# A change to a kernel

A Trainium2 kernel in raw Bass. Each change is traced through the code before it is run; then its result is given, and at the end why.

## The inputs

From the reference program:

~~~python
kernel_name = 'mk_conv_seq_d4_conv_nchw128_r2_a26876'
~~~

The reference program's inputs, by name, type and shape:

~~~text
x: float32 [4, 64, 32, 32]
L0_conv_w1: float32 [64, 64]
L0_conv_b1: float32 [64]
L0_conv_w2: float32 [64, 64]
L0_conv_b2: float32 [64]
L0_conv_w3: float32 [64, 64]
L0_conv_b3: float32 [64]
L0_conv_wd1: float32 [64, 64]
L0_conv_bd1: float32 [64]
L0_conv_wd2: float32 [64, 64]
L0_conv_bd2: float32 [64]
L0_conv_alpha: float32 []
L1_conv_w1: float32 [64, 64, 3, 3]
L1_conv_alpha1: float32 [1]
L1_conv_gamma1: float32 [64]
L1_conv_beta1: float32 [64]
L1_conv_w2: float32 [64, 64, 3, 3]
L1_conv_alpha2: float32 [1]
L1_conv_gamma2: float32 [64]
L1_conv_beta2: float32 [64]
L2_conv_w1: float32 [64, 64, 3, 3]
L2_conv_w2: float32 [64, 64, 3, 3]
L2_conv_gamma1: float32 [64]
L2_conv_beta1: float32 [64]
L2_conv_mean1: float32 [64]
L2_conv_var1: float32 [64]
L2_conv_gamma2: float32 [64]
L2_conv_beta2: float32 [64]
L2_conv_mean2: float32 [64]
L2_conv_var2: float32 [64]
L3_conv_w1: float32 [16, 64]
L3_conv_g1: float32 [16]
L3_conv_b1: float32 [16]
L3_conv_x_min: float32 [16, 4]
L3_conv_x_max: float32 [16, 4]
L3_conv_y_min: float32 [16, 4]
L3_conv_y_max: float32 [16, 4]
L3_conv_g2: float32 [64]
L3_conv_b2: float32 [64]
~~~

## The kernel

This version passes the check below. Parts that the changes do not touch are left out, as marked.

~~~python
from contextlib import ExitStack
import concourse.bass as bass
from concourse import mybir
F32 = mybir.dt.float32
BF16 = mybir.dt.bfloat16
F32R = mybir.dt.float32r
ALU = mybir.AluOpType
ACT = mybir.ActivationFunctionType
AX = mybir.AxisListType
NB, C, H, W = 4, 64, 32, 32
S2 = W // 2
HW = H * W
HALF = H * S2
JT = HW // 128
PITCH = S2 + 1
PAD = 1 + (H + 2) * PITCH + 1
OC, BOX = 16, 4
EPS = 1e-5
MAGIC = 12582912.0
QN, QP = -4.0, 3.0
LEVELS = 15.0
LSQ_G = float((C * C * 9 * QP) ** -0.5)
(P_B1, P_B2, P_B3, P_BD1, P_BD2, P_ALPHA, P_LA, P_L1G, P_L1B, P_L2G, P_L2B, P_L2M, P_L2V, P_G1, P_BT1,
 P_G2, P_BT2, P_XMAX, P_XMIN, P_YMAX, P_YMIN, P_W1) = (
    0, 1, 2, 3, 4, 5, 6, 8, 10, 12, 14, 16, 18, 20, 21, 22, 38, 54, 118, 182, 246, 310)
P_COLS = 326
K_ID, K_AVG2, K_AVG8, K_AVGQ, K_IR, K_IR1, K_JW, K_JW1, K_MASK = 0, 128, 256, 384, 512, 544, 576, 608, 640
K_COLS = 644
WA_COLS = 640
NA, NBW = 384, 192
WARM = 10
RELU_DVE = (0, 8)
D_AFTER = 5
H_BANK, HT_BANK, AVG_BANK = 6, 4, 5
BANKS = ((6, 4, 5, 0), (7, 1, 2, 3))
LAG = 2
def c_after(b):
    return 2
def b_after(b):
    return 1 if b == 0 else 0
def attention_uses():
    uses = [("C", 0), ("B", 0)]
    for b in range(NB):
        for t in range(JT):
            uses.append(("S", b * JT + t))
            if b == 0 and t == 0:
                uses.append(("D", 0))
            if b + 1 < NB and t in (b_after(b), c_after(b), D_AFTER):
                uses.append(({b_after(b): "B", c_after(b): "C", D_AFTER: "D"}[t], b + 1))
    return uses
def build(nc, x, wa, wconv, par, cst, out):
    uses = attention_uses()
    by_act, by_dve = [], []
    for n, (kind, _) in enumerate(uses):
        by_act.append((by_act[-1] if by_act else 0) + (kind != "D"))
        by_dve.append((by_dve[-1] if by_dve else 0) + (kind == "D"))
    act_after = {u: by_act[n] for n, u in enumerate(uses)}
    slot_of = {u: n % 3 for n, u in enumerate(uses)}
    with ExitStack() as ctx:
        def sb(name, shape, dt=F32):
            return ctx.enter_context(nc.sbuf_tensor(name, [128] + shape, dt))
        def sem(name):
            return ctx.enter_context(nc.semaphore(name))
        def sems(name, n):
            return [sem(f"{name}{i}") for i in range(n)]
        parm = sb("parm", [P_COLS])
        consts = sb("consts", [K_COLS])
        ident_bf = sb("ident_bf", [128], BF16)
        wq = sb("wq", [4, 6, 128], F32R)
        img = sb("img", [2, NB, PAD], F32R)
        spin = sb("spin", [512], BF16)
        y1 = sb("y1", [NB, HALF])
        box_t = sb("box_t", [3, C * H])
        rows_w = sb("rows_w", [OC, BOX * H])
# ... lines 75 to 79 left out
        nb2 = sb("nb2", [1])
        bd = sb("bd", [1])
# ... lines 82 to 111 left out
        def sa(name, shape, dt=F32):
            return att.enter_context(nc.sbuf_tensor(name, [128] + shape, dt))
        xd = sa("xd", [NB, HALF])
        b32 = sa("b32", [2, HW])
        c32 = sa("c32", [2, HALF])
        d32 = sa("d32", [2, JT, C])
        dz = sa("dz", [4, C])
        probs = sa("probs", [3, HW])
        nmax = sa("nmax", [NB * JT])
        zsum = sa("zsum", [NB * JT])
        rz = sa("rz", [NB * JT])
        wbc = sa("wbc", [256])
        wdd = sa("wdd", [WA_COLS - 256])
        wds = sa("wds", [128])
        wval = sa("wval", [C])
        b3b = sa("b3b", [128])
        brow = sa("brow", [C])
        att.close()
        cols_blk = sb("cols_blk", [C, NB, W])
        y2 = sb("y2", [NB, HALF])
        y3 = sb("y3", [NB, HALF])
        tmp = sb("tmp", [2, HALF])
        tmpo = sb("tmpo", [2, HALF])
        x15 = sb("x15", [NB, HALF])
        q_in = sb("q_in", [2, HALF], BF16)
        xi = sb("xi", [NB, HALF], BF16)
        hs = sb("hs", [HALF])
        hblk = sb("hblk", [OC, 128])
        edge_buf = [rows_w[:].rearrange("q o n -> q (o n)")] + [box_t[:, i, :] for i in range(3)]
        xf, fo, ts = (box_t[:, i, :].rearrange("q (o n) -> q o n", o=OC) for i in range(3))
        ps = ctx.enter_context(nc.psum_tensor("ps", [128, 8, 512], F32))
        def slot(u):
            n = slot_of[u]
            return ps[:, 2 * n:2 * n + 2, :].rearrange("q a n -> q (a n)")
        y_of = (y1, y2, y3)
        def image(part, b, kh=1, ds=0, q=slice(0, 128)):
            first = 1 + PITCH * kh + ds
            return img[q, part, b, first:first + H * PITCH].rearrange("q (r s) -> q r s", s=PITCH)[:, :, 0:S2]
        def as_rows(t):
            return t.rearrange("q (r s) -> q r s", s=S2)
        x_in = sems("x_in", NB)
        par_in, wa_in, cst_in, wconv_in = (sem(n) for n in ("par_in", "wa_in", "cst_in", "wconv_in"))
        w_sum, w_fold, w_val, biases = (sem(n) for n in ("w_sum", "w_fold", "w_val", "biases"))
        warm_zero, b_first = sem("warm_zero"), sem("b_first")
        wdd_in, edge_sum, edge_clip = sem("wdd_in"), sem("edge_sum"), sem("edge_clip")
        act_step, d_done = sem("act_step"), sem("d_done")
        bc_ready, d_ready, s_ready = sem("bc_ready"), sem("d_ready"), sem("s_ready")
        max_ready, rz_ready, dz_ready, pv_done = sem("max_ready"), sem("rz_ready"), sem("dz_ready"), sem("pv_done")
# ... lines 160 to 179 left out
            "f_stat", "f_avg", "f_sqr", "f_vavg", "f_ve", "f_sqrt", "f_bias", "f_scale", "f_add", "f_out"))
        chain = sem("dve_chain")
        pchain = sem("pool_chain")
        stored, f_out_dve = sem("stored"), sem("f_out_dve")
        warm = spin[:]
        block = ctx.enter_context(nc.Block())
        @block.sync
        def _(sp):
            sp.dma_start(xd[:, 0, :], x[:, 0:HALF]).then_inc(x_in[0], 16)
            sp.dma_start(xd[:, 1, :], x[:, HALF:2 * HALF]).then_inc(x_in[1], 16)
            sp.dma_start(consts[:], cst).then_inc(cst_in, 16)
            for b in range(2, NB):
                sp.dma_start(xd[:, b, :], x[:, b * HALF:(b + 1) * HALF]).then_inc(x_in[b], 16)
            sp.dma_start(wraw[:].rearrange("q k n -> q (k n)"), wconv).then_inc(wconv_in, 16)
            for g in range(4):
                by_dve_relu = sum(o < 4 * (g + 1) for o in RELU_DVE)
                sp.wait_ge(f_out, 4 * (g + 1) - by_dve_relu)
                sp.wait_ge(f_out_dve, by_dve_relu)
                sp.dma_start(out[:, 512 * g:512 * (g + 1)],
                             fo[:, 4 * g:4 * g + 4, :].rearrange("q o n -> q (o n)")).then_inc(stored, 16)
            sp.wait_ge(stored, 64)
        @block.tensor
        def _(pe):
            mm = nc.tensor.matmul
            pe.wait_ge(warm_zero, 1)
            for _ in range(WARM):
                mm(ps[:, 6, :], warm[:, 0:128], warm, start=True, stop=True)
            def wait_slot(n):
                if n >= 3:
                    if uses[n - 3][0] == "D":
                        pe.wait_ge(d_done, by_dve[n - 3])
                    else:
                        pe.wait_ge(act_step, by_act[n - 3])
                        if n == 4:
                            pe.wait_ge(b_first, 1)
            def project(n, kind, b):
                pe.wait_ge(x_in[b], 16)
                wait_slot(n)
                o = slot((kind, b))
                if kind == "C":
                    mm(o[:, 0:HALF], wbc[:, 128:256], xd[:, b, :], start=True, stop=True).then_inc(bc_ready, 1)
                    return
                if kind == "D" and b == 0:
                    pe.wait_ge(w_val, 1)
                if kind == "D":
                    for i in range(JT // 2):
                        for p in range(2):
                            q = slice(64 * p, 64 * p + 64)
                            last = mm(o[:, 512 * p + 64 * i:512 * p + 64 * i + 64],
                                      xd[q, b, 128 * i:128 * i + 128], wval[q, :], start=True, stop=True)
                    last.then_inc(d_ready, 1)
                    return
                for p in range(2):
                    q = slice(64 * p, 64 * p + 64)
                    last = mm(o[:, 512 * p:512 * p + 512], wbc[q, 0:128], xd[q, b, :], start=True, stop=True)
                last.then_inc(bc_ready, 1)
            def scores(n, g):
                b, t = divmod(g, JT)
                if g == 0:
                    pe.wait_ge(act_step, 1)
                    pe.wait_ge(b_first, 1)
                elif g == JT // 2:
                    pe.wait_ge(act_step, 2)
                elif t == 0:
                    pe.wait_ge(act_step, act_after[("B", b)])
                    pe.wait_ge(act_step, act_after[("C", b)])
                wait_slot(n)
                o = slot(("S", g))
                j = slice(128 * t, 128 * t + 128)
                for p in range(2):
                    q = slice(64 * p, 64 * p + 64)
                    last = mm(o[:, 512 * p:512 * p + 512], b32[q, b % 2, j], c32[q, b % 2, :], start=True, stop=True)
                last.then_inc(s_ready, 1)
            def values(g):
                b, t = divmod(g, JT)
                y = ps[:, 6 + b % 2, :]
                if t == 0:
                    if b >= 2:
                        pe.wait_ge(gen[0], b - 1)
                    mm(y, wds[:], xd[:, b, :], start=True, stop=False)
                pe.wait_ge(dz_ready, g + 1)
                for p in range(2):
                    last = mm(y[64 * p:64 * p + 64, :], dz[:, g % 4, :], probs[:, g % 3, 512 * p:512 * p + 512],
                              start=False, stop=t == JT - 1)
                last.then_inc(pv_done, 1)
            pe.wait_ge(wa_in, 16)
            for n, (kind, i) in enumerate(uses):
                if kind == "S":
                    scores(n, i)
                    if i == 0:
                        pe.wait_ge(w_sum, 2)
                        mm(ps[:, 7, 0:64], wdd[0:64, 0:128], wds[0:64, 0:64], start=True, stop=True)
                        mm(ps[:, 7, 64:128], b3b[0:64, :], wds[0:64, 0:64], start=True, stop=True).then_inc(w_fold, 1)
                    if i >= LAG:
                        values(i - LAG)
                else:
                    project(n, kind, i)
            def arrived(k, b, part):
                if k == 3:
                    pe.wait_ge(q_ready, b + 1)
                else:
                    pe.wait_ge((hi_done, lo_done)[part], NB * k + b + 1)
            def main_taps(k, b, part, begin=True):
                arrived(k, b, part)
                for kh in range(3):
                    mm(ps[:, BANKS[k % 2][b], :], wq[:, k, kh, :], image(part, b, kh),
                       start=begin and part == kh == 0, stop=False)
            def side_taps(k, even, odd, begin=False, stop=False):
                n, down = (3, 0) if k < 2 else (2, 1)
                last = (1 if k < 3 else 0, n - 1)
                for part in range(last[0] + 1):
                    for a in range(n):
                        end = stop and (part, a) == last
                        o = mm(ps[:, BANKS[k % 2][odd], :], wq[64:128, k, 3 + a, :],
                               image(part, odd, a + down, -1, slice(64, 128)),
                               start=begin and part == a == 0, stop=end)
                        e = mm(ps[:, BANKS[k % 2][even], :], wq[0:64, k, 3 + a, :],
                               image(part, even, a, 1, slice(0, 64)), start=False, stop=end)
                done = conv_done[k] if stop else sides_done
                o.then_inc(done, 1)
                e.then_inc(done, 1)
            swaps = [0]
            def swap_images():
                swaps[0] += 2
                pe.wait_ge(sides_done, swaps[0])
            def convolve(k, b, begin=True):
                main_taps(k, b, 0, begin)
                main_taps(k, b, 1, begin)
            def convolve_rest(k):
                side_taps(k, 0, 1)
                convolve(k, 2)
                swap_images()
                side_taps(k, 1, 0, stop=True)
                arrived(k, 3, 0)
                arrived(k, 3, 1)
                side_taps(k, 2, 3, begin=True)
                convolve(k, 3, begin=False)
                swap_images()
                side_taps(k, 3, 2, stop=True)
            def keep_busy(n, bank):
                for _ in range(n):
                    mm(ps[:, bank, :], ident_bf[:], spin[:], start=True, stop=True)
            def average(k):
                spare = BANKS[1 - k][3]
                keep_busy(4, spare)
                pe.wait_ge(bn_mv[k], 1)
                mm(ps[:, BANKS[1 - k][0], 0:2], consts[:, K_AVG2:K_AVG2 + 128], mv[:, k, :],
                   start=True, stop=True).then_inc(bn_avg[k], 1)
                keep_busy((9, 15)[k], spare)
            pe.wait_ge(wq_ready[0], 5)
# ... lines 330 to 335 left out
            values(NB * JT - 1)
            pe.wait_ge(act_step, act_after[("S", NB * JT - 1)])
            convolve(0, 1)
            convolve_rest(0)
# ... lines 340 to 357 left out
            def residual(b, s):
                col = xi[:, b, :].rearrange("q (r s) -> q r s", s=S2)[:, :, s]
                pick = ident_bf[:].rearrange("q (p o x) -> q p o x", p=2, x=BOX)
                for x_ in range(BOX):
                    last = mm(ps[32 * x_:32 * x_ + 32, BANKS[1][b], 32 * s:32 * s + 32], col, pick[:, :, :, x_],
                              start=True, stop=True)
                return last
            def bottleneck(b):
                pe.wait_ge(xi_ready, b + 1)
                for i in range(3):
                    last = mm(ps[32 * b:32 * b + 32, H_BANK, :], wp[:, i, :], xi[:, b, :], start=i == 0, stop=i == 2)
                return last
            def residuals(b, h):
                for s in range(8 * h, 8 * h + 8):
                    last = residual(b, s)
                last.then_inc(xt_ready, 1)
# ... lines 374 to 387 left out
            pe.wait_ge(h_mv, 1)
            mm(ps[:, AVG_BANK, 0:2], consts[:, K_AVG8:K_AVG8 + 128], hmv[:], start=True, stop=True).then_inc(h_avg, 1)
            keep_busy(3, BANKS[0][3])
            pe.wait_ge(h_var, 1)
            mm(ps[:, HT_BANK, 0:1], consts[:, K_AVG8:K_AVG8 + 128], h_v[:], start=True, stop=True).then_inc(h_vavg, 1)
            residuals(2, 0)
            residuals(2, 1)
# ... lines 395 to 407 left out
            def box_rows(g):
                pe.wait_ge(xf_ready, g + 1)
                for o in range(4 * g, 4 * g + 4):
                    last = mm(ps[:, BANKS[1][g], 128 * (o % 4):128 * (o % 4) + 128], hblk[:, o, :], rows_w[:, o, :],
                              start=True, stop=True)
                last.then_inc(t_ready, 1)
            def box_columns(g):
                pe.wait_ge(ts_act, g + 1)
                for o in range(4 * g, 4 * g + 4):
                    for x_ in range(BOX):
                        last = mm(ps[32 * x_:32 * x_ + 32, BANKS[0][g], 128 * (o % 4):128 * (o % 4) + 128],
                                  ts[:, o, 32 * x_:32 * x_ + 32],
                                  cols_blk[:, BOX * o + x_].rearrange("q b j -> q (b j)"), start=True, stop=True)
                last.then_inc(f_ready, 1)
            box_rows(0)
# ... lines 423 to 430 left out
            avg, means, variances = consts[:, K_AVGQ:K_AVGQ + 128], ps[:, BANKS[1][0], 0:OC], ps[:, BANKS[1][1], 0:OC]
            mm(means, avg, st2[:, :, 1], start=True, stop=False)
            mm(means, avg, st2[:, :, 4], start=False, stop=True).then_inc(f_avg, 1)
            mm(variances, avg, st2[:, :, 2], start=True, stop=False)
            mm(variances, avg, st2[:, :, 5], start=False, stop=False)
            pe.wait_ge(f_sqr, 1)
            mm(variances, avg, f_sq[:, :, 0], start=False, stop=False)
            mm(variances, avg, f_sq[:, :, 1], start=False, stop=True).then_inc(f_vavg, 1)
        @block.scalar
        def _(act):
            act.dma_start(wbc[:], wa[:, 0:256]).then_inc(wa_in, 16)
            act.dma_start(parm[:], par).then_inc(par_in, 16)
            act.dma_start(wdd[:], wa[:, 256:WA_COLS]).then_inc(wdd_in, 16)
            def run(o, i, f, **kw):
                return nc.scalar.activation(o, i, f, **kw)
            def b_out(b):
                act.wait_ge(bc_ready, 2 * b + 1)
                run(b32[:, b % 2, :], slot(("B", b)), ACT.Identity, bias=parm[:, P_B1:P_B1 + 1]).then_inc(act_step, 1)
            def c_out(b):
                act.wait_ge(bc_ready, 2 * b + 2)
                run(c32[:, b % 2, :], slot(("C", b))[:, 0:HALF], ACT.Identity, bias=nb2[:], scale=-1.0)\
                    .then_inc(act_step, 1)
            def exponentials(g):
                act.wait_ge(max_ready, g + 1)
                if g >= 3:
                    act.wait_ge(pv_done, g - 2)
                run(probs[:, g % 3, :], slot(("S", g)), ACT.Exp, bias=nmax[:, g:g + 1], scale=-1.0,
                    accum_out=zsum[:, g:g + 1]).then_inc(act_step, 1)
            def image_out(k, b, src, func, **kw):
                run(image(0, b), as_rows(src), func, **kw).then_inc(hi_done, 1)
                run(y_of[k][:, b, :], src, func, **kw).then_inc(gen[k], 1)
            def block0_out(b):
                act.wait_ge(pv_done, JT * (b + 1))
                image_out(0, b, ps[:, 6 + b % 2, :], ACT.Identity, bias=bd[:])
            act.wait_ge(warm_zero, 1)
            run(zsum[:, 0:1], warm[:, 0:1], ACT.Exp)
            act.wait_ge(par_in, 16)
            act.wait_ge(biases, 2)
            act.wait_ge(bc_ready, 1)
            run(c32[:, 0, :], slot(("C", 0))[:, 0:HALF], ACT.Identity, bias=nb2[:], scale=-1.0).then_inc(act_step, 1)
            act.wait_ge(bc_ready, 2)
            run(b32[:, 0, HALF:HW], slot(("B", 0))[:, HALF:HW], ACT.Identity, bias=parm[:, P_B1:P_B1 + 1])\
                .then_inc(act_step, 1)
            for kind, i in uses:
                if kind != "S":
                    continue
                b, t = divmod(i, JT)
                exponentials(i)
                if b + 1 < NB:
                    if t == b_after(b):
                        b_out(b + 1)
                    if t == c_after(b):
                        c_out(b + 1)
                if t == 4 and b >= 1:
                    block0_out(b - 1)
                if i == NB * JT - 3:
                    act.wait_ge(wconv_in, 16)
                    run(wraw[:, 2:4, 0:512], wraw[:, 2:4, 0:512], ACT.Tanh).then_inc(tanh_done, 1)
            block0_out(NB - 1)
            act.wait_ge(ev_var, 1)
            run(ev_rstd[:], ev_var_r[:], ACT.Sqrt).then_inc(ev_sqrt, 1)
            act.wait_ge(bn_var[0], 1)
            run(bn_rstd[:, 0:1], bn_recip[:, 0:1], ACT.Sqrt).then_inc(bn_sqrt[0], 1)
            act.wait_ge(bn_ready[0], 2)
            for b in range(NB):
                image_out(1, b, ps[:, BANKS[0][b], :], ACT.Relu, bias=bn_b[:, 0:1], scale=bn_a[:, 0:1])
            act.wait_ge(cols_ready, 1)
            for b in range(NB):
                run(cols_blk[:, :, b, :], box_t[:, 2, :].rearrange("q (k j) -> q k j", j=W), ACT.Copy,
                    scale=consts[:, K_MASK + b:K_MASK + b + 1]).then_inc(cols_placed, 1)
            act.wait_ge(bn_var[1], 1)
            run(bn_rstd[:, 1:2], bn_recip[:, 1:2], ACT.Sqrt).then_inc(bn_sqrt[1], 1)
            act.wait_ge(bn_ready[1], 2)
            act.wait_ge(ev_ready, 1)
            def inner(b):
                act.wait_ge(conv_done[2], b + 1)
                if b < 2:
                    act.wait_ge(gen[2], b + 3)
                else:
                    act.wait_ge(q_ready, b - 1)
                run(tmp[:, b % 2, :], ps[:, BANKS[0][b], :], ACT.Relu, bias=ev_bias[:, 0:1], scale=ev_scale[:, 0:1])\
                    .then_inc(q_relu, 1)
            def outer_out(b):
                act.wait_ge(sum_ready, b + 1)
                image_out(2, b, tmp[:, b % 2, :], ACT.Relu, bias=bn_b[:, 1:2])
            def scaled(b):
                act.wait_ge(gen[2], b + 1)
                run(x15[:, b, :], y3[:, b, :], ACT.Identity, bias=ev_bias[:, 1:2], scale=LEVELS)\
                    .then_inc(x15_ready, 1)
# ... lines 520 to 531 left out
            def x_out(b):
                act.wait_ge(xt_ready, 2 * (b + 1))
                run(xf[:, :, 32 * b:32 * b + 32], ps[:, BANKS[1][b], :].rearrange("q (j o) -> q o j", o=OC), ACT.Copy,
                    scale=1.0 / LEVELS).then_inc(xf_ready, 1)
            def rows_out(g):
                act.wait_ge(t_ready, g + 1)
                run(ts[:, 4 * g:4 * g + 4, :].rearrange("q o n -> q (o n)"), ps[:, BANKS[1][g], :], ACT.Copy)\
                    .then_inc(ts_act, 1)
            x_out(0)
            x_out(1)
            act.wait_ge(h_ve, 1)
            run(h_rstd[:], h_recip[:], ACT.Sqrt).then_inc(h_sqrt, 1)
            act.wait_ge(h_ab, 2)
            run(hs[:].rearrange("q (s r) -> q r s", r=H), ps[:, H_BANK, :].rearrange("q (r s) -> q r s", s=S2),
                ACT.Relu, bias=h_b[:], scale=h_a[:]).then_inc(h_ready, 1)
            x_out(2)
            act.wait_ge(hblk_zero, 1)
            act.wait_ge(tr_ready, 1)
            for q in range(2):
                rows = slice(32 * q, 32 * q + 32)
                run(hblk[rows, :, rows], ps[rows, HT_BANK, :].rearrange("q (m o) -> q o m", o=OC), ACT.Copy)\
                    .then_inc(hblk_act, 1)
            x_out(3)
            for g in range(4):
                rows_out(g)
            act.wait_ge(f_ve, 1)
            run(f_rstd[:], f_recip[:], ACT.Sqrt).then_inc(f_sqrt, 1)
            act.wait_ge(f_bias, 1)
            for o in range(OC):
                if o not in RELU_DVE:
                    act.wait_ge(f_add, o + 1)
                    run(fo[:, o, :], fo[:, o, :], ACT.Relu, bias=f_b[:, o:o + 1]).then_inc(f_out, 1)
        @block.vector
        def _(dve):
            V = nc.vector
            links = [0]
            def link(ins):
                links[0] += 1
                ins.then_inc(chain, 1)
                dve.wait_ge(chain, links[0])
            V.memset(warm, 0.0).then_inc(warm_zero, 1)
            images = img[:].rearrange("q i b n -> q (i b) n").bitcast(F32)
            V.memset(images[:, :, 0:1 + PITCH], 0.0).then_inc(borders_zero, 1)
            V.memset(images[:, :, PAD - 1 - PITCH:PAD], 0.0).then_inc(borders_zero, 1)
            V.memset(images[:, :, 2 * PITCH:2 * PITCH + H * PITCH].rearrange("q i (r s) -> q i r s", s=PITCH)[:, :, :, 0], 0.0)\
                .then_inc(borders_zero, 1)
            dve.wait_ge(par_in, 16)
            V.tensor_scalar(nb2[:], parm[:, P_B2:P_B2 + 1], -1.0, None, ALU.mult).then_inc(biases, 1)
            V.tensor_tensor(bd[:], parm[:, P_BD1:P_BD1 + 1], parm[:, P_BD2:P_BD2 + 1], ALU.add).then_inc(biases, 1)
            V.tensor_copy(b3b[:], parm[:, P_B3:P_B3 + 1].to_broadcast([128, 128])).then_inc(w_sum, 1)
            def first_half_of_b():
                dve.wait_ge(bc_ready, 2)
                V.tensor_scalar(b32[:, 0, 0:HALF], slot(("B", 0))[:, 0:HALF], parm[:, P_B1:P_B1 + 1], None, ALU.add)\
                    .then_inc(b_first, 1)
            def value_weights():
                dve.wait_ge(w_fold, 1)
                alpha = parm[:, P_ALPHA:P_ALPHA + 1]
                V.tensor_scalar(wval[:], ps[:, 7, 0:64], alpha, None, ALU.mult).then_inc(w_val, 1)
                link(V.tensor_scalar(brow[:], ps[:, 7, 64:128], alpha, None, ALU.mult))
            def d_out(b):
                dve.wait_ge(d_ready, b + 1)
                if b >= 2:
                    dve.wait_ge(dz_ready, JT * (b - 1))
                both = slot(("D", b)).rearrange("q (p n) -> q p n", p=2)[:, :, 0:256]
                V.tensor_tensor(d32[:, b % 2].rearrange("q (p t) c -> q p t c", p=2),
                                both.rearrange("q p (t c) -> q p t c", c=C),
                                brow[:].unsqueeze(1).unsqueeze(1).to_broadcast([128, 2, JT // 2, C]), ALU.add)\
                    .then_inc(d_done, 1)
            def normalise(g):
                b, t = divmod(g, JT)
                dve.wait_ge(act_step, act_after[("S", g)])
                V.reciprocal(rz[:, g:g + 1], zsum[:, g:g + 1]).then_inc(rz_ready, 1)
                dve.wait_ge(rz_ready, g + 1)
                if t == 0:
                    dve.wait_ge(d_done, b + 1)
                if g >= 4:
                    dve.wait_ge(pv_done, g - 3)
                V.tensor_scalar(dz[:, g % 4, :], d32[:, b % 2, t, :], rz[:, g:g + 1], None, ALU.mult)\
                    .then_inc(dz_ready, 1)
            def low_part(k, b):
                dve.wait_ge(hi_done, NB * k + b + 1)
                dve.wait_ge(gen[k], b + 1)
                V.tensor_tensor(image(1, b), as_rows(y_of[k][:, b, :]), image(0, b).bitcast(F32), ALU.subtract)\
                    .then_inc(lo_done, 1)
            def place_b(k, src, nbw):
                for half in range(2):
                    q = slice(64 * half, 64 * half + 64)
                    o = slice(64 * (1 - half), 64 * (1 - half) + 64)
                    yield wq[q, k, 3:3 + nbw, o], src[q, NA:NA + 64 * nbw].rearrange("q (a n) -> q a n", n=64)
            def lsq_scales():
                la = parm[:, P_LA:P_LA + 2]
                link(V.tensor_scalar(lsq_t[:], la, LSQ_G, None, ALU.mult))
                link(V.tensor_tensor(lsq[:], la, lsq_t[:], ALU.subtract))
                link(V.tensor_tensor(lsq[:], lsq_t[:], lsq[:], ALU.add))
                link(V.reciprocal(lsq_r[:], lsq[:]))
                link(V.tensor_tensor(lsq_sq[:], lsq[:], lsq[:], ALU.mult))
                link(V.tensor_tensor(lsq_gain[:], lsq[:], parm[:, P_L1G:P_L1G + 2], ALU.mult))
                link(V.tensor_scalar(ev_add[:], parm[:, P_L2V:P_L2V + 2], EPS, None, ALU.add))
                V.reciprocal(ev_var_r[:], ev_add[:]).then_inc(ev_var, 1)
            def lsq_round(k):
                dve.wait_ge(wconv_in, 16)
                dve.wait_ge(wq_zero, 1)
                w = wtmp[:, k, :]
                link(V.tensor_scalar(w, wraw[:, k, :], lsq_r[:, k:k + 1], QP, ALU.mult, ALU.min))
                link(V.tensor_scalar(w, w, QN, MAGIC, ALU.max, ALU.add))
                V.tensor_scalar(wq[:, k, 0:3, :], w[:, 0:NA].rearrange("q (a n) -> q a n", n=128), MAGIC, None,
                                ALU.subtract).then_inc(wq_ready[k], 3)
            def lsq_side(k):
                for o, i in place_b(k, wtmp[:, k, :], 3):
                    V.tensor_scalar(o, i, MAGIC, None, ALU.subtract).then_inc(wq_ready[k], 1)
            def tanh_max():
                dve.wait_ge(tanh_done, 1)
                V.tensor_reduce(wmax[:], wraw[:, 2:4, 0:NA], AX.X, ALU.max, apply_absolute_value=True)\
                    .then_inc(wmax_part, 1)
            def tanh_scale():
                dve.wait_ge(wmax_done, 1)
                link(V.tensor_scalar(wden[:], wmax_all[:], 2.0, None, ALU.mult))
                link(V.reciprocal(wden[:], wden[:]))
            def tanh_weights(k):
                n = NA + 128
                w = wtmp[:, k - 2, 0:n]
                dve.wait_ge(wq_ready[k - 2], 5)
                link(V.tensor_scalar(w, wraw[:, k, 0:n], wden[:, k - 2:k - 1], 0.5, ALU.mult, ALU.add))
                link(V.tensor_scalar(w, w, LEVELS, MAGIC, ALU.mult, ALU.add))
                V.tensor_scalar(wq[:, k, 0:3, :], w[:, 0:NA].rearrange("q (a n) -> q a n", n=128), MAGIC,
                                LEVELS / 2, ALU.subtract, ALU.subtract).then_inc(wq_ready[k], 3)
                for o, i in place_b(k, w, 2):
                    V.tensor_scalar(o, i, MAGIC, LEVELS / 2, ALU.subtract, ALU.subtract).then_inc(wq_ready[k], 1)
                dve.wait_ge(wq_ready[k], 5)
                V.memset(wq[0:64, k, 0, 64:128].bitcast(F32), 0.0).then_inc(wq_ready[k], 1)
                V.memset(wq[64:128, k, 2, 0:64].bitcast(F32), 0.0).then_inc(wq_ready[k], 1)
            def clip_edges(i):
                v = edge_buf[i]
                dve.wait_ge(edge_sum, i + 1)
                V.tensor_scalar(v, v, 0.0, 1.0, ALU.max, ALU.min).then_inc(edge_clip, 1)
            dve.wait_ge(wdd_in, 16)
            V.tensor_tensor(wds[:], wdd[:, 128:256], wdd[:, 256:384], ALU.add).then_inc(w_sum, 1)
            first_half_of_b()
            value_weights()
            for kind, i in uses:
                if kind == "D":
                    d_out(i)
                if kind != "S":
                    continue
                b, t = divmod(i, JT)
                dve.wait_ge(s_ready, i + 1)
                V.tensor_reduce(nmax[:, i:i + 1], slot(("S", i)), AX.X, ALU.min).then_inc(max_ready, 1)
                if i >= 1:
                    normalise(i - 1)
                if b >= 1:
                    if t == 6:
                        low_part(0, b - 1)
                if i == 8:
                    lsq_scales()
                if i == 16:
                    lsq_round(0)
                if i == 16:
# ... lines 689 to 700 left out
            def normalisation(k):
                c = slice(k, k + 1)
                avg = ps[:, BANKS[1 - k][0], 0:2]
                V.bn_aggr(mv[:, k, :], st[:, k].rearrange("q b n -> q (b n)")).then_inc(bn_mv[k], 1)
                dve.wait_ge(bn_avg[k], 1)
                dve.wait_ge(bn_mv[k], 1)
                link(V.tensor_tensor(bn_dev[:, c], mv[:, k, 0:1], avg[:, 0:1], ALU.subtract))
                link(V.scalar_tensor_tensor(bn_v[:, c], bn_dev[:, c], bn_dev[:, c], avg[:, 1:2], ALU.mult, ALU.add))
                link(V.tensor_scalar(bn_v[:, c], bn_v[:, c], lsq_sq[:, c], EPS, ALU.mult, ALU.add))
                V.reciprocal(bn_recip[:, c], bn_v[:, c]).then_inc(bn_var[k], 1)
# ... lines 711 to 713 left out
                V.scalar_tensor_tensor(bn_b[:, c], bn_mg[:, c], bn_rstd[:, c], parm[:, P_L1B + k:P_L1B + k + 1],
                                       ALU.mult, ALU.add).then_inc(bn_ready[k], 1)
                dve.wait_ge(bn_ready[k], 2)
            def inner_normalisation():
                eg, eb, em = (parm[:, p:p + 2] for p in (P_L2G, P_L2B, P_L2M))
                dve.wait_ge(ev_sqrt, 1)
                link(V.tensor_tensor(ev_gain[:], ev_rstd[:], eg, ALU.mult))
                link(V.tensor_tensor(ev_shift[:], em, ev_gain[:], ALU.mult))
                link(V.tensor_tensor(ev_add[:], eb, ev_shift[:], ALU.subtract))
                link(V.tensor_scalar(ev_bias[:], ev_add[:], LEVELS, None, ALU.mult))
                link(V.tensor_scalar(ev_scale[:, 0:1], ev_gain[:, 0:1], 2.0, None, ALU.mult))
                V.tensor_scalar(ev_scale[:, 1:2], ev_gain[:, 1:2], 2.0 / LEVELS, None, ALU.mult).then_inc(ev_ready, 1)
                dve.wait_ge(ev_ready, 1)
            def link_stats(k, b):
                dve.wait_ge(conv_done[k], b + 1)
                link(V.bn_stats(st[:, k, b, :], ps[:, BANKS[k][b], :]))
# ... lines 730 to 742 left out
            def add_residual(b):
                if b >= 2:
                    dve.wait_ge(gen[2], b - 1)
                V.scalar_tensor_tensor(tmp[:, b % 2, :], ps[:, BANKS[1][b], :], bn_a[:, 1:2], y1[:, b, :],
                                       ALU.mult, ALU.add).then_inc(sum_ready, 1)
            def round_inner(b):
                v = tmp[:, b % 2, :]
                dve.wait_ge(q_relu, b + 1)
                V.tensor_scalar(q_in[:, b % 2, :], v, MAGIC, MAGIC, ALU.add, ALU.subtract).then_inc(q_int, 1)
                dve.wait_ge(q_int, b + 1)
                V.tensor_scalar(image(0, b), as_rows(q_in[:, b % 2, :]), LEVELS, None, ALU.min).then_inc(q_ready, 1)
            def outer(b):
                v = tmpo[:, b % 2, :]
                dve.wait_ge(conv_done[3], b + 1)
                dve.wait_ge(x15_ready, b + 1)
                link(V.scalar_tensor_tensor(v, ps[:, BANKS[1][b], :], ev_scale[:, 1:2], x15[:, b, :],
                                            ALU.mult, ALU.add))
                link(V.tensor_scalar(xi[:, b, :], v, MAGIC, MAGIC, ALU.add, ALU.subtract))
                V.tensor_scalar(xi[:, b, :], xi[:, b, :], 0.0, LEVELS, ALU.max, ALU.min).then_inc(xi_ready, 1)
# ... lines 762 to 782 left out
            link(V.tensor_tensor(h_dev[:], hmv[:, 0:1], ps[:, AVG_BANK, 0:1], ALU.subtract))
            V.scalar_tensor_tensor(h_v[:], h_dev[:], h_dev[:], hmv[:, 1:2], ALU.mult, ALU.add).then_inc(h_var, 1)
            link(V.tensor_scalar(h_gain[:], parm[:, P_G1:P_G1 + 1], 1.0 / LEVELS, None, ALU.mult))
            link(V.scalar_tensor_tensor(h_mg[:], ps[:, AVG_BANK, 0:1], -1.0, h_gain[:], ALU.mult, ALU.mult))
# ... lines 787 to 814 left out
            dve.wait_ge(f_sqrt, 1)
            V.tensor_tensor(f_a[:], f_rstd[:], parm[:, P_G2:P_G2 + OC], ALU.mult).then_inc(f_scale, 1)
            V.tensor_tensor(f_mgr[:], f_mg[:], f_rstd[:], ALU.mult).then_inc(f_scale, 1)
            dve.wait_ge(f_scale, 2)
            dve.wait_ge(xf_ready, NB)
            for o in range(OC):
                V.scalar_tensor_tensor(fo[:, o, :], ps[:, BANKS[0][o // 4], 128 * (o % 4):128 * (o % 4) + 128],
                                       f_a[:, o:o + 1], xf[:, o, :], ALU.mult, ALU.add).then_inc(f_add, 1)
                if o == 0:
                    V.tensor_tensor(f_b[:], f_mgr[:], parm[:, P_BT2:P_BT2 + OC], ALU.add).then_inc(f_bias, 1)
                if o - 1 in RELU_DVE:
                    dve.wait_ge(f_bias, 1)
# ... lines 827 to 830 left out
        def _(pool):
            G = nc.gpsimd
            links = [0]
            def link(ins):
                links[0] += 1
                ins.then_inc(pchain, 1)
                pool.wait_ge(pchain, links[0])
            G.memset(wq[:].bitcast(F32), 0.0).then_inc(wq_zero, 1)
            pool.wait_ge(wq_zero, 1)
            pool.wait_ge(cst_in, 16)
            G.tensor_copy(ident_bf[:], consts[:, K_ID:K_ID + 128]).then_inc(id_ready, 1)
            pool.wait_ge(id_ready, 1)
            def edge(i, offset, table):
                G.tensor_tensor(edge_buf[i].rearrange("q (k j) -> q k j", j=W),
                                parm[:, offset:offset + C].unsqueeze(2).to_broadcast([128, C, W]),
                                consts[:, table:table + W].unsqueeze(1).to_broadcast([128, C, W]), ALU.add)\
                    .then_inc(edge_sum, 1)
                pool.wait_ge(edge_sum, i + 1)
            pool.wait_ge(par_in, 16)
            w1 = parm[:, P_W1:P_W1 + OC]
            link(G.memset(wp[:], 0.0))
            link(G.tensor_copy(w1p[:, 0, :], w1))
            link(G.tensor_tensor(w1f[:], w1, w1p[:, 0, :], ALU.subtract))
            link(G.tensor_copy(w1p[:, 1, :], w1f[:]))
            link(G.tensor_tensor(w1p[:, 2, :], w1f[:], w1p[:, 1, :], ALU.subtract))
            link(G.tensor_copy(wp[0:64, :, 0:OC], w1p[0:64]))
            G.tensor_copy(wp[64:128, :, OC:2 * OC], w1p[64:128]).then_inc(wp_ready, 1)
            pool.wait_ge(wp_ready, 1)
            edge(0, P_XMAX, K_IR1)
            edge(1, P_XMIN, K_IR)
            edge(2, P_YMAX, K_JW1)
            edge(3, P_YMIN, K_JW)
            pool.wait_ge(wmax_part, 1)
            G.partition_all_reduce(wmax_all[:], wmax[:], 128, bass.bass_isa.ReduceOp.max).then_inc(wmax_done, 1)
            pool.wait_ge(wmax_done, 1)
            pool.wait_ge(edge_clip, 2)
            G.tensor_tensor(edge_buf[0], edge_buf[0], edge_buf[1], ALU.subtract).then_inc(rows_ready, 1)
            pool.wait_ge(rows_ready, 1)
            pool.wait_ge(edge_clip, 4)
            G.tensor_tensor(edge_buf[3], edge_buf[2], edge_buf[3], ALU.subtract).then_inc(cols_ready, 1)
            pool.wait_ge(cols_ready, 1)
            pool.wait_ge(pv_done, NB * JT)
            G.memset(hblk[:], 0.0).then_inc(hblk_zero, 1)
            pool.wait_ge(hblk_zero, 1)
def constants():
    import numpy as np
    k = np.zeros((128, K_COLS), np.float32)
    q = np.arange(128)
    k[:, K_ID:K_ID + 128] = np.eye(128)
    k[:, K_AVG2:K_AVG2 + 128] = (q[:, None] % 64 == q[None] % 64) / 2
    k[:, K_AVG8:K_AVG8 + 128] = (q[:, None] % 16 == q[None] % 16) / 8
    k[:, K_AVGQ:K_AVGQ + 128] = (q[:, None] // 32 == q[None] // 32) / 64
    n = np.arange(32)
    r = q % 32
    w = 8 * (q // 8 % 4) + 2 * (q // 32) + q % 2
    k[:, K_IR:K_IR + 32] = n - r[:, None]
    k[:, K_IR1:K_IR1 + 32] = n - r[:, None] + 1
    k[:, K_JW:K_JW + 32] = n - w[:, None]
    k[:, K_JW1:K_JW1 + 32] = n - w[:, None] + 1
    k[:, K_MASK:K_MASK + 4] = (q[:, None] // 2 % 4) == np.arange(4)
    return k
def kernel(**inputs):
    import numpy as np
    import concourse.bacc as bacc
    from concourse.bass_utils import run_bass_kernel_spmd
    a = {n: np.asarray(v) for n, v in inputs.items()}
    x = a["x"].reshape(NB, C, H, S2, 2).transpose(4, 1, 0, 2, 3).reshape(2 * C, NB * HALF)
    def twice(m, axis=0):
        return np.concatenate([m, m], axis=axis)
    l0 = {n: a["L0_conv_" + n] for n in ("w1", "w2", "w3", "wd1", "wd2")}
    def diagonal(m):
        z = np.zeros_like(m)
        return np.concatenate([np.concatenate([m, z], axis=1), np.concatenate([z, m], axis=1)])
    wa = np.concatenate([twice(twice(l0["w1"].T), 1), diagonal(l0["w2"].T), twice(twice(l0["w3"]), 1),
                         diagonal(l0["wd1"].T), diagonal(l0["wd2"].T)], axis=1)
    def taps(w, picks):
        t = w.transpose(1, 2, 3, 0)
        return np.concatenate([np.concatenate([t[:, kh, kw, :] for kh, kw in picks[p]], axis=1) for p in range(2)])
    col = {(0, 0): 1, (1, 0): 2, (0, 1): 0, (1, 1): 1}
    main = [[(kh, col[i, o]) for kh in range(3) for o in range(2)] for i in range(2)]
    side1 = [[(kh, 2) for kh in range(3)], [(kh, 0) for kh in range(3)]]
    side2 = [[(0, 2), (1, 2), (2, 2)], [(1, 0), (2, 0), (0, 0)]]
    wconv = np.concatenate([taps(a[n], [m + s for m, s in zip(main, side)]) for n, side in (
        ("L1_conv_w1", side1), ("L1_conv_w2", side1), ("L2_conv_w1", side2), ("L2_conv_w2", side2))], axis=1)
    def column(v, n=1):
        return np.tile(np.ravel(v), n)[:, None]
    def everywhere(v):
        return np.broadcast_to(np.ravel(v)[None], (128, np.size(v)))
    cols = [column(a["L0_conv_" + n], 2) for n in ("b1", "b2", "b3", "bd1", "bd2")]
    cols += [column(a[n], 128) for n in ("L0_conv_alpha", "L1_conv_alpha1", "L1_conv_alpha2")]
    cols += [column(a["L1_conv_" + n], 2) for n in ("gamma1", "gamma2", "beta1", "beta2")]
    cols += [column(a["L2_conv_" + n], 2) for n in (
        "gamma1", "gamma2", "beta1", "beta2", "mean1", "mean2", "var1", "var2")]
    cols += [column(a["L3_conv_" + n], 8) for n in ("g1", "b1")]
    cols += [np.repeat(a["L3_conv_" + n].reshape(OC, BOX).T, 32, axis=0) for n in ("g2", "b2")]
    cols += [everywhere(a["L3_conv_" + n]) for n in ("x_max", "x_min", "y_max", "y_min")]
    cols.append(twice(a["L3_conv_w1"].T))
    par = np.concatenate(cols, axis=1)
    sent = {"x": x, "wa": wa, "wconv": wconv, "par": par, "cst": constants()}
    sent = {n: np.ascontiguousarray(v) for n, v in sent.items()}
    nc = bacc.Bacc("TRN2", target_bir_lowering=False, num_devices=1)
    args = [nc.dram_tensor(n, v.shape, mybir.dt.from_np(v.dtype), kind="ExternalInput").ap() for n, v in sent.items()]
    args.append(nc.dram_tensor("out", (128, OC * 128), F32, kind="ExternalOutput").ap())
    build(nc, *args)
    r = run_bass_kernel_spmd(nc, [sent], core_ids=[0])
    got = r.results[0]["out"].reshape(BOX, H, OC, NB, W)
    return np.ascontiguousarray(got.transpose(3, 2, 0, 1, 4)).reshape(NB, C, H, W)
~~~

## The check

Each version is built for the chip and then run in the instruction-level simulator with its race detector on. The run must end, and the outputs must be finite and agree with the reference within bounds. A version can fail by a data race, a semaphore race, a deadlock, NaN or inf, wrong values, a read of memory that it has not written, or a refusal by the build. The simulator fills memory that was never written with NaN and refuses most reads of bytes that still belong to an earlier tile.

## Change 1, to the kernel above

~~~diff
--- before.py
+++ after.py
@@ -26,9 +26,10 @@
 P_COLS = 326
 K_ID, K_AVG2, K_AVG8, K_AVGQ, K_IR, K_IR1, K_JW, K_JW1, K_MASK = 0, 128, 256, 384, 512, 544, 576, 608, 640
 K_COLS = 644
-WA_COLS = 640
+HEAD = 6
+WA_COLS = 640 + HEAD
 NA, NBW = 384, 192
-WARM = 10
+WARM = 7
 RELU_DVE = (0, 8)
 D_AFTER = 5
 H_BANK, HT_BANK, AVG_BANK = 6, 4, 5
@@ -43,7 +44,7 @@
     for b in range(NB):
         for t in range(JT):
             uses.append(("S", b * JT + t))
-            if b == 0 and t == 0:
+            if b == 0 and t == 1:
                 uses.append(("D", 0))
             if b + 1 < NB and t in (b_after(b), c_after(b), D_AFTER):
                 uses.append(({b_after(b): "B", c_after(b): "C", D_AFTER: "D"}[t], b + 1))
@@ -120,8 +121,8 @@
         nmax = sa("nmax", [NB * JT])
         zsum = sa("zsum", [NB * JT])
         rz = sa("rz", [NB * JT])
-        wbc = sa("wbc", [256])
-        wdd = sa("wdd", [WA_COLS - 256])
+        wbc = sa("wbc", [256 + HEAD])
+        wdd = sa("wdd", [WA_COLS - 256 - HEAD])
         wds = sa("wds", [128])
         wval = sa("wval", [C])
         b3b = sa("b3b", [128])
@@ -147,6 +148,8 @@
         def image(part, b, kh=1, ds=0, q=slice(0, 128)):
             first = 1 + PITCH * kh + ds
             return img[q, part, b, first:first + H * PITCH].rearrange("q (r s) -> q r s", s=PITCH)[:, :, 0:S2]
+        def head(p):
+            return wbc[:, 256 + p:257 + p]
         def as_rows(t):
             return t.rearrange("q (r s) -> q r s", s=S2)
         x_in = sems("x_in", NB)
@@ -186,7 +189,10 @@
         @block.sync
         def _(sp):
             sp.dma_start(xd[:, 0, :], x[:, 0:HALF]).then_inc(x_in[0], 16)
+            sp.wait_ge(wa_in, 16)
+            sp.dma_start(wdd[:], wa[:, 256 + HEAD:WA_COLS]).then_inc(wdd_in, 16)
             sp.dma_start(xd[:, 1, :], x[:, HALF:2 * HALF]).then_inc(x_in[1], 16)
+            sp.dma_start(parm[:], par).then_inc(par_in, 16)
             sp.dma_start(consts[:], cst).then_inc(cst_in, 16)
             for b in range(2, NB):
                 sp.dma_start(xd[:, b, :], x[:, b * HALF:(b + 1) * HALF]).then_inc(x_in[b], 16)
@@ -202,8 +208,10 @@
         def _(pe):
             mm = nc.tensor.matmul
             pe.wait_ge(warm_zero, 1)
-            for _ in range(WARM):
-                mm(ps[:, 6, :], warm[:, 0:128], warm, start=True, stop=True)
+            def keep_warm(n):
+                for _ in range(n):
+                    mm(ps[:, 6, :], warm[:, 0:128], warm, start=True, stop=True)
+            keep_warm(WARM)
             def wait_slot(n):
                 if n >= 3:
                     if uses[n - 3][0] == "D":
@@ -211,7 +219,7 @@
                     else:
                         pe.wait_ge(act_step, by_act[n - 3])
                         if n == 4:
-                            pe.wait_ge(b_first, 1)
+                            pe.wait_ge(b_first, 2)
             def project(n, kind, b):
                 pe.wait_ge(x_in[b], 16)
                 wait_slot(n)
@@ -236,11 +244,13 @@
             def scores(n, g):
                 b, t = divmod(g, JT)
                 if g == 0:
+                    keep_warm(3)
                     pe.wait_ge(act_step, 1)
-                    pe.wait_ge(b_first, 1)
+                if g in (0, 1):
+                    pe.wait_ge(b_first, g + 1)
                 elif g == JT // 2:
                     pe.wait_ge(act_step, 2)
-                elif t == 0:
+                elif g > 0 and t == 0:
                     pe.wait_ge(act_step, act_after[("B", b)])
                     pe.wait_ge(act_step, act_after[("C", b)])
                 wait_slot(n)
@@ -266,7 +276,7 @@
             for n, (kind, i) in enumerate(uses):
                 if kind == "S":
                     scores(n, i)
-                    if i == 0:
+                    if i == 1:
                         pe.wait_ge(w_sum, 2)
                         mm(ps[:, 7, 0:64], wdd[0:64, 0:128], wds[0:64, 0:64], start=True, stop=True)
                         mm(ps[:, 7, 64:128], b3b[0:64, :], wds[0:64, 0:64], start=True, stop=True).then_inc(w_fold, 1)
@@ -438,14 +448,12 @@
             mm(variances, avg, f_sq[:, :, 1], start=False, stop=True).then_inc(f_vavg, 1)
         @block.scalar
         def _(act):
-            act.dma_start(wbc[:], wa[:, 0:256]).then_inc(wa_in, 16)
-            act.dma_start(parm[:], par).then_inc(par_in, 16)
-            act.dma_start(wdd[:], wa[:, 256:WA_COLS]).then_inc(wdd_in, 16)
+            act.dma_start(wbc[:], wa[:, 0:256 + HEAD]).then_inc(wa_in, 16)
             def run(o, i, f, **kw):
                 return nc.scalar.activation(o, i, f, **kw)
             def b_out(b):
                 act.wait_ge(bc_ready, 2 * b + 1)
-                run(b32[:, b % 2, :], slot(("B", b)), ACT.Identity, bias=parm[:, P_B1:P_B1 + 1]).then_inc(act_step, 1)
+                run(b32[:, b % 2, :], slot(("B", b)), ACT.Identity, bias=head(P_B1)).then_inc(act_step, 1)
             def c_out(b):
                 act.wait_ge(bc_ready, 2 * b + 2)
                 run(c32[:, b % 2, :], slot(("C", b))[:, 0:HALF], ACT.Identity, bias=nb2[:], scale=-1.0)\
@@ -464,12 +472,11 @@
                 image_out(0, b, ps[:, 6 + b % 2, :], ACT.Identity, bias=bd[:])
             act.wait_ge(warm_zero, 1)
             run(zsum[:, 0:1], warm[:, 0:1], ACT.Exp)
-            act.wait_ge(par_in, 16)
             act.wait_ge(biases, 2)
             act.wait_ge(bc_ready, 1)
             run(c32[:, 0, :], slot(("C", 0))[:, 0:HALF], ACT.Identity, bias=nb2[:], scale=-1.0).then_inc(act_step, 1)
             act.wait_ge(bc_ready, 2)
-            run(b32[:, 0, HALF:HW], slot(("B", 0))[:, HALF:HW], ACT.Identity, bias=parm[:, P_B1:P_B1 + 1])\
+            run(b32[:, 0, HALF:HW], slot(("B", 0))[:, HALF:HW], ACT.Identity, bias=head(P_B1))\
                 .then_inc(act_step, 1)
             for kind, i in uses:
                 if kind != "S":
@@ -575,17 +582,18 @@
             V.memset(images[:, :, PAD - 1 - PITCH:PAD], 0.0).then_inc(borders_zero, 1)
             V.memset(images[:, :, 2 * PITCH:2 * PITCH + H * PITCH].rearrange("q i (r s) -> q i r s", s=PITCH)[:, :, :, 0], 0.0)\
                 .then_inc(borders_zero, 1)
-            dve.wait_ge(par_in, 16)
-            V.tensor_scalar(nb2[:], parm[:, P_B2:P_B2 + 1], -1.0, None, ALU.mult).then_inc(biases, 1)
-            V.tensor_tensor(bd[:], parm[:, P_BD1:P_BD1 + 1], parm[:, P_BD2:P_BD2 + 1], ALU.add).then_inc(biases, 1)
-            V.tensor_copy(b3b[:], parm[:, P_B3:P_B3 + 1].to_broadcast([128, 128])).then_inc(w_sum, 1)
+            dve.wait_ge(wa_in, 16)
+            V.tensor_scalar(nb2[:], head(P_B2), -1.0, None, ALU.mult).then_inc(biases, 1)
+            V.tensor_tensor(bd[:], head(P_BD1), head(P_BD2), ALU.add).then_inc(biases, 1)
+            V.tensor_copy(b3b[:], head(P_B3).to_broadcast([128, 128])).then_inc(w_sum, 1)
             def first_half_of_b():
                 dve.wait_ge(bc_ready, 2)
-                V.tensor_scalar(b32[:, 0, 0:HALF], slot(("B", 0))[:, 0:HALF], parm[:, P_B1:P_B1 + 1], None, ALU.add)\
-                    .then_inc(b_first, 1)
+                for cols in (slice(0, 128), slice(128, HALF)):
+                    V.tensor_scalar(b32[:, 0, cols], slot(("B", 0))[:, cols], head(P_B1), None, ALU.add)\
+                        .then_inc(b_first, 1)
             def value_weights():
                 dve.wait_ge(w_fold, 1)
-                alpha = parm[:, P_ALPHA:P_ALPHA + 1]
+                alpha = head(P_ALPHA)
                 V.tensor_scalar(wval[:], ps[:, 7, 0:64], alpha, None, ALU.mult).then_inc(w_val, 1)
                 link(V.tensor_scalar(brow[:], ps[:, 7, 64:128], alpha, None, ALU.mult))
             def d_out(b):
@@ -664,18 +672,21 @@
                 v = edge_buf[i]
                 dve.wait_ge(edge_sum, i + 1)
                 V.tensor_scalar(v, v, 0.0, 1.0, ALU.max, ALU.min).then_inc(edge_clip, 1)
+            first_half_of_b()
             dve.wait_ge(wdd_in, 16)
             V.tensor_tensor(wds[:], wdd[:, 128:256], wdd[:, 256:384], ALU.add).then_inc(w_sum, 1)
-            first_half_of_b()
+            dve.wait_ge(par_in, 16)
             value_weights()
             for kind, i in uses:
-                if kind == "D":
+                if kind == "D" and i >= 1:
                     d_out(i)
                 if kind != "S":
                     continue
                 b, t = divmod(i, JT)
                 dve.wait_ge(s_ready, i + 1)
                 V.tensor_reduce(nmax[:, i:i + 1], slot(("S", i)), AX.X, ALU.min).then_inc(max_ready, 1)
+                if i == 1:
+                    d_out(0)
                 if i >= 1:
                     normalise(i - 1)
                 if b >= 1:
@@ -901,8 +912,12 @@
     def diagonal(m):
         z = np.zeros_like(m)
         return np.concatenate([np.concatenate([m, z], axis=1), np.concatenate([z, m], axis=1)])
-    wa = np.concatenate([twice(twice(l0["w1"].T), 1), diagonal(l0["w2"].T), twice(twice(l0["w3"]), 1),
-                         diagonal(l0["wd1"].T), diagonal(l0["wd2"].T)], axis=1)
+    def column(v, n=1):
+        return np.tile(np.ravel(v), n)[:, None]
+    head = [column(a["L0_conv_" + n], 2) for n in ("b1", "b2", "b3", "bd1", "bd2")]
+    head.append(column(a["L0_conv_alpha"], 128))
+    wa = np.concatenate([twice(twice(l0["w1"].T), 1), diagonal(l0["w2"].T)] + head + [
+        twice(twice(l0["w3"]), 1), diagonal(l0["wd1"].T), diagonal(l0["wd2"].T)], axis=1)
     def taps(w, picks):
         t = w.transpose(1, 2, 3, 0)
         return np.concatenate([np.concatenate([t[:, kh, kw, :] for kh, kw in picks[p]], axis=1) for p in range(2)])
@@ -912,8 +927,6 @@
     side2 = [[(0, 2), (1, 2), (2, 2)], [(1, 0), (2, 0), (0, 0)]]
     wconv = np.concatenate([taps(a[n], [m + s for m, s in zip(main, side)]) for n, side in (
         ("L1_conv_w1", side1), ("L1_conv_w2", side1), ("L2_conv_w1", side2), ("L2_conv_w2", side2))], axis=1)
-    def column(v, n=1):
-        return np.tile(np.ravel(v), n)[:, None]
     def everywhere(v):
         return np.broadcast_to(np.ravel(v)[None], (128, np.size(v)))
     cols = [column(a["L0_conv_" + n], 2) for n in ("b1", "b2", "b3", "bd1", "bd2")]
~~~

### Trace

1. Hunks in diff order.
 - Constants: `HEAD = 6`, `WA_COLS = 646`, `WARM` 10 to 7.
 - `attention_uses`: D0 goes after S1 instead of after S0.
 - `wbc` 256 to 262 columns; `wdd` 646-262 = 384.
 - `head(p)` is column 256+p of `wbc`.
 - SP: waits `wa_in`, then issues `wdd`, and takes over `parm`.
 - PE: `keep_warm`, `b_first` 2 in `wait_slot`, new branches in `scores`, and the fold into bank 7 at i == 1.
 - ACT: one load; bias from `head`; the `par_in` wait is gone.
 - DVE: early biases from `head`; `first_half_of_b` in two pieces and earlier; `par_in` wait later; `d_out(0)` at i == 1.
 - Host: `wa` gets six columns; `column` moves up.

2. Layout of `wa`. The parts are 128 (w1), 128 (w2), 6, 128 (w3), 128, 128 = 646 columns. `wbc` takes 0:262 and `wdd` takes 262:646, which is 384 wide. The head order b1, b2, b3, bd1, bd2, alpha matches P_B1..P_ALPHA = 0..5. `column(..., 2)` of 64 values and `column(alpha, 128)` both give 128 rows. `wdd[:, 128:256]` is still wd1 and `wdd[0:64, 0:128]` still w3. Values are the same as before.

3. Slots. The new list is n0 C0, n1 B0, n2 S0, n3 S1, n4 D0, n5 B1, n6 S2, n7 C1, n8 S3. Only n3 and n4 are swapped, so all later numbering holds.
 - Banks: C0 0-1, B0 2-3, S0 4-5, S1 0-1, D0 2-3, B1 4-5, S2 0-1, C1 2-3.
 - `by_act`: 1, 2, 3, 4, 4, 5, 6, 7.
 - ACT issues C0, half of B0, exp 0, exp 1, B1, exp 2, C1, which is the same order as the counts.

4. Does each reuse of a slot wait for its readers?
 - S1 (n3) waits `act_step` 1: ACT has read C0, its only reader.
 - D0 (n4) waits `act_step` 2 and `b_first` 2: ACT has read bank 3, and both DVE pieces have read bank 2.
 - B1 waits `act_step` 3; exp 0 follows `max_ready` 1, so the DVE reduction is covered too.
 - S2 waits 4, likewise for S1.
 - C1 (n7) sees `uses[4]` = D and waits `d_done` 1. The test `n == 4` still names the reuse of B0, now by D0. All closed.

5. Can `scores` read `b32` too early? The two DVE pieces write columns 0:128 and 128:512.
 - g=0 reads 0:128 after `b_first` 1, and `c32` after `act_step` 1.
 - g=1 reads 128:256 after `b_first` 2; g=2 and 3 are behind it on PE.
 - g=4 takes the `elif g == JT // 2` branch and waits `act_step` 2 for ACT's half.
 - g=8 has t == 0 and waits for B1 and C1 through `act_after`; `g > 0` changes nothing there.
 
 While DVE runs its second piece on bank 2, ACT reads bank 3 and PE writes banks 4-5, then 0-1. No shared bank.

6. Does the new order lock up?
 - DVE: biases after `wa_in`, `first_half_of_b` after `bc_ready` 2, then `wdd_in`, `w_sum` 2, `par_in`, then waits `w_fold`.
 - PE: C0, B0, S0, S1, waits `w_sum` 2, folds, then D0 waits `w_val` 1.
 
 S0 and S1 need only `act_step` 1 and `b_first` 2, both produced before DVE blocks. ACT needs `biases` 2 and `bc_ready`. `value_weights` gives `w_val`, D0 runs and gives `d_ready` 1.
 DVE at i=0 reduces S0; at i=1 it reduces S1, then runs `d_out(0)`, then `normalise(0)` with `d_done` 1 met and `act_step` 3 from exp 0. PE at i=2 runs S2 after `act_step` 4, then `values(0)` waits `dz_ready` 1, already coming from i=1. DVE waits `s_ready` 3 only after that. B1 needs exp 0, and that needs only `max_ready` 1. No cycle.

7. Is D0 handled once? The loop branch `kind == "D" and i >= 1` skips D0, and `if i == 1` calls it. At i == 1 b is 0, so this happens once. For D1 (n11) the loop order is after S5, as before. `brow` is written through `link`, whose chain wait precedes `d_out(0)`.

8. Bank 6 and bank 7. `keep_warm(3)` writes bank 6 from `warm`, after `warm_zero` 1. The first user is `values(0)` on PE itself with `start=True`, and PE matmuls run in program order. The fold writes bank 7 before `w_fold`; DVE reads it; PE next writes bank 7 at `values(8)`. `values(0)` has then waited `dz_ready` 1, which comes after the `brow` link. Closed.

9. The removed wait on ACT. ACT reads `head(P_B1)` with no wait of its own on `wa_in`. It waits `biases` 2, and DVE raises that after `dve.wait_ge(wa_in, 16)`; `bc_ready` also follows PE's `wa_in` wait. The Trainium skill's DMA page says that the full 16 means all data landed, and the chain carries it. The printed ACT code has no remaining `parm` read. Lines 520 to 531 are left out, but they are late, behind DVE waits that follow `par_in`.

10. Other DMA arrivals. `wdd` is read by DVE after `wdd_in`, and by PE after `w_sum` 2, of which one increment is the `wds` add. `w_sum` gets exactly two increments, from `b3b` and `wds`. `parm` is read by DVE first in `lsq_scales` at i=8, after `par_in`, and Pool waits `par_in` itself. Every semaphore still has one DMA on it. SP's wait on `wa_in` depends only on ACT's first instruction.

11. Does the extra lifetime or the 24-byte growth of `wbc` hurt aliasing? By printed tensors, `xd` to `rz` take 38272 bytes, so `wbc` spans 38272 to 39320 and `brow` ends at about 42400. After `att.close()` `cols_blk` takes 32768 bytes, `y2` runs to 40960, `y3` to 49152. The pairs are unchanged: `y2` over `wbc`, `wdd` and the start of `wds`, `y3` over the rest. The last `head` read is `b_out(3)` on ACT at i=16, counted in `act_step`. `y2` is written by ACT long after, behind `bn_ready`, which depends on PE convolutions that waited the last `act_step`. The later set, about 80 KiB, is larger than the attention set, so the peak does not grow.

12. Operands. The scalars from `wbc` are [128, 1] fp32 in SBUF beside PSUM or SBUF inputs, one PSUM tensor at most per instruction. `head(P_B3).to_broadcast` has the same form as before. These are legal.

13. Forecast. No fault found. The riskiest new accesses are ACT's bias read from `wbc` without a direct `wa_in` wait, closed by `act.wait_ge(biases, 2)`, and D0 over B0's banks, closed by `pe.wait_ge(b_first, 2)` with `act_step` 2. The version is expected to pass.

Verdict before the run: it passes the check (chance of passing: 94 in 100).

### Result

The version passed the check. It also gave the right result on a Trainium2 chip.

## Why change 1 passed

A near version deadlocked:

~~~text
DeadlockException: Deadlock detected!
simulate(): machine quiescent with 31 timeline(s) still parked — deadlock:
  core 0 I-1093: parked on SemWait { wait: SyncWait { sync_type: semaphore, id: 122, ant_name: Some("max_ready"), wait_mode: sem_ge_imm, wait_value: Some(3), wait_reg: None }, receive_overhead_ns: 8 }
  core 0 I-125: parked on SemWait { wait: SyncWait { sync_type: semaphore, id: 124, ant_name: Some("dz_ready"), wait_mode: sem_ge_imm, wait_value: Some(1), wait_reg: None }, receive_overhead_ns: 29 }
[cut]
~~~

From that version to this one:

~~~diff
--- before.py
+++ after.py
@@ -679,5 +679,5 @@
             value_weights()
             for kind, i in uses:
-                if kind == "D":
+                if kind == "D" and i >= 1:
                     d_out(i)
                 if kind != "S":
@@ -686,4 +686,6 @@
                 dve.wait_ge(s_ready, i + 1)
                 V.tensor_reduce(nmax[:, i:i + 1], slot(("S", i)), AX.X, ALU.min).then_inc(max_ready, 1)
+                if i == 1:
+                    d_out(0)
                 if i >= 1:
                     normalise(i - 1)
~~~

The place most easily broken is DVE's order around D0. The change puts `("D", 0)` after S1 in `uses`, while `normalise(0)` runs inside the S iteration `i == 1`. Since its t is 0, `normalise(0)` waits `dve.wait_ge(d_done, b + 1)`, that is `d_done` 1, and only `d_out(0)` on the same queue raises it to 1. The version holds because `if i == 1: d_out(0)` stands before `normalise(i - 1)`, and `kind == "D" and i >= 1` keeps D0 from being handled twice.

The near version reached `d_out(0)` only through the D entry, after `normalise(0)`. DVE would wait for an increment that it issues later itself. Its message fits. `max_ready` 3 is ACT's `exponentials(2)`, which needs the reduction at i=2. `dz_ready` 1 is PE's `values(0)`, which needs `normalise(0)`. DVE's own park on `d_done` follows from the code; the printed part of the message does not name it.

The deciding rule comes from the code: an increment that a queue waits for must not come only from a later instruction of that queue. In the earlier kernel D0 stood before S1 in `uses`, so `d_out(0)` preceded `normalise(0)`. On PE, D0 needs `act_step` 2, `b_first` 2 and `w_val` 1, none of which depends on `normalise(0)`.

The trace in hindsight. The forecast was right. Step 6 decided it: it runs `d_out(0)` at i=1 before `normalise(0)`, and step 7 shows that D0 is handled once. The near version's deadlock confirms that this order matters, though the closing step ranked other accesses as riskiest.

Step 10 is false in "Every semaphore still has one DMA on it": `stored` takes four DMAs, 16 each, and is waited for only at 64, so no harm follows. Step 5 is loose where it lets PE write banks 0-1 while DVE runs its second piece: S1 waits `b_first` 2, which that piece raises, so the write comes after it, and the conclusion stands. The slot table, the `by_act` values and the byte sums of step 11 (38272, 39320, about 42400, 49152) recount correctly. Step 9 leaned in part on left-out ACT lines for `parm`. The pass settles that doubt for the checker, and the chip run gave the right result.

To carry over. When an entry of a shared schedule list moves, recheck in each engine's own loop that the call raising a semaphore (here `d_out(0)` for `d_done`) still comes before that engine's wait on it (here in `normalise(0)`).
